# A change to a kernel

A Trainium2 kernel in Tile for eight cores. Each change is traced through the code before it is run; then its result is given, and at the end why.

## The inputs

From the reference program:

~~~python
kernel_name = 'mk_conv_preact_d4_conv_nchw32_r4_824ed0'
~~~

The reference program's inputs, by name, type and shape, before any split over the cores:

~~~text
x: bfloat16 [16, 32, 64, 64]
L0_conv_weights_r: bfloat16 [4, 32, 32, 8, 16]
L0_conv_weights_i: bfloat16 [4, 32, 32, 8, 16]
L1_conv_gain: bfloat16 [1, 6]
L2_conv_weight: bfloat16 [32, 32, 5, 5]
L3_conv_weights: bfloat16 [32, 32, 64, 64]
~~~

## The kernel

This version passes the check below. Parts that the changes do not touch are left out, as marked.

~~~python
import numpy as np
import ml_dtypes
from concourse import mybir
from concourse.libnrt import PhysicalAddress, get_dma_mask_from_physical, logical_to_physical_core_id
BF = mybir.dt.bfloat16
FP = mybir.dt.float32
ALU = mybir.AluOpType
ACT = mybir.ActivationFunctionType
AX = mybir.AxisListType
GROUPS = [list(range(8))]
ALL = ("core_a", "core_b", "hbm")
def input_shard_spec():
# ... lines 13 to 18 left out
def make_consts():
    C, F = {}, {}
    n = np.arange(64)
    th = 2*np.pi*np.outer(n, n)/64
    cos, sin = np.cos(th), np.sin(th)
    e2 = np.eye(2)
    kxs = list(range(14)) + list(range(50, 64))
    def fwd(halves, extra, order, dc):
        blk = {"r": cos, "-r": -cos, "i": -sin, "-i": sin}
        cols = []
        for a in range(2):
            for k in zip(*halves):
                for kk in k:
                    cols += [blk[order[a][0]][kk], blk[order[a][1]][kk]]
        if extra is not None:
            for a in range(2):
                cols += [blk[order[a][0]][extra], blk[order[a][1]][extra]]
        m = np.array(cols).T
        w = m.shape[1] + (2 if dc else 0)
        out = np.zeros((2, 64, 2, w))
        for p in range(2):
            out[p, :, p, :m.shape[1]] = m
            if dc:
                out[p, :, p, -1] = 0.5
                out[1-p, :, p, -1] = -0.5
        return out.reshape(128, 2*w)
    xo = (("i", "r"), ("-r", "i"))
    C["f0"] = fwd((kxs[:14], kxs[14:]), None, xo, True)
    bd = lambda m: np.kron(e2, m)
    il = lambda m: np.kron(m, e2)
    ib = lambda m: np.einsum("ij,bc->ibcj", m, e2).reshape(2*m.shape[0], 2*m.shape[1])
    c16, s16 = cos[:16].T.copy(), sin[:16].T.copy()
    c16z = c16.copy(); c16z[:, 0] = 0
    C["c0"], C["s0"], C["c0z"] = bd(c16), bd(s16), bd(c16z)
    o16 = np.zeros((64, 16)); o16[:, 0] = 1
    C["on0"] = bd(o16)
    C["avg"] = np.full((128, 128), 1/8192)
    C["ident"] = np.eye(128)
    al = np.full((16, 1), 2.0); al[0] = 1
    es = lambda r, i: np.concatenate([il(r), il(i)], 1)
    C["e0r"] = es(al*cos[:16], al*sin[:16])
    C["e0i"] = es(-al*sin[:16], al*cos[:16])
    def fin(cr, ci):
        K = cr.shape[0]
# ... lines 63 to 67 left out
        return np.concatenate(list(out.reshape(4, 4*K, 128)), 1)
    C["g0"] = fin(cos[kxs]/4096, -sin[kxs]/4096)
    q = np.arange(8)
    F8 = [np.ones(8)/np.sqrt(8)]
    fr = [0]
    for k in (1, 2, 3):
        F8 += [np.cos(2*np.pi*k*q/8)/2, np.sin(2*np.pi*k*q/8)/2]
        fr += [k, k]
    F8 += [np.cos(np.pi*q)/np.sqrt(8)]
    fr = np.array(fr + [4])
    B8 = np.kron(np.eye(8), np.array(F8).T)
    C["b1"] = bd(B8)
    C["b2"] = il(B8)
    C["b3"] = il(B8.T)
    hp = lambda m: np.einsum("ij,pq->pijq", m, e2).reshape(128, 128)
    C["b4"] = hp(B8.T)
    C["idp"] = hp(np.eye(64))
# ... lines 85 to 90 left out
    C["sob"] = np.tile(np.concatenate([sm, df], 1)/32, (2, 1))
    C["dw"], C["sw"] = il(df), il(sm)
    C["pavg"] = il(np.kron(np.eye(8), np.ones((8, 8)))/64)
    C["bones"] = il(np.ones((64, 64))/64)
    C["wtm"] = np.repeat(np.kron(np.eye(8), np.ones((8, 1))), 2, 0)
    pad = np.zeros((64, 68))
    for j, s in enumerate([1] + list(range(64)) + [62, 61, 2]):
        pad[s, j] = 1
    C["pad"] = il(pad)
# ... lines 100 to 107 stand in the diff
    C["c3"], C["s3"], C["c3z"], C["c3n"], C["on3"] = ib(cos), ib(sin), ib(c64z), ib(-cos), ib(o64)
    C["e3r"] = es(cos, sin)
    C["e3i"] = es(-sin, cos)
    cr = 2*cos[:32].copy(); cr[0] = 1
    ci = -2*sin[:32]; ci[0] = cos[32]
    g3 = np.zeros((2, 4, 4, 32, 4, 16))
    for o in range(4):
        for i, m in enumerate((cr/4096, ci/4096)):
            g3[i, :, o, :, o] = m.reshape(32, 16, 4).transpose(2, 0, 1)
    C["g3"] = np.concatenate(list(g3.reshape(8, 128, 64)), 1)
    c = np.arange(128) % 32
    F["q"] = (c[:, None]//2 == c[None]//2)/8192.0
    P, NB = 8, 6
    ky = np.arange(P, dtype=np.float32); ky = np.minimum(ky, P-ky)
    kx = np.arange(P//2+1, dtype=np.float32)
    r = np.sqrt(ky[:, None]**2 + kx[None]**2)
    r = np.clip(r/np.float32(np.sqrt(2.0*(P//2)**2)+1e-08), 0, 1).astype(np.float32)
    cen = np.linspace(0, 1, NB).astype(np.float32)
    w = np.maximum(1 - np.abs(r[None]-cen[:, None, None])/np.float32(1/(NB-1)), 0)
    w = w/(w.sum(0, keepdims=True)+1e-8)
    hf = (r >= 0.6).astype(np.float32)
    wk = w[:, fr][:, :, fr]
    hk = hf[fr][:, fr]
    F["mw"] = np.repeat(np.tile(np.transpose(wk, (2, 0, 1)), (8, 1, 1)), 2, 0).reshape(128, 48)
    F["hf"] = np.repeat(np.tile(0.5*hk.T, (8, 1)), 2, 0)
    F["gm"] = (np.arange(128)[:, None] % 32 // 2 == np.arange(16)[None]) * 1.0
    C["ones"] = np.ones((128, 1))
# ... lines 135 to 140 stand in the diff
def kernel(tc, ins, outs):
    nc = tc.nc
    x, out = ins["x"], outs[0]
    C, F = make_consts()
    V, S, T, G = nc.vector, nc.scalar, nc.tensor, nc.gpsimd
    with tc.sbuf_pool(name="sb", bufs=1) as sb, \
         tc.psum_pool(name="ps", bufs=5) as pp, \
         tc.psum_pool(name="pk", bufs=3) as pk, \
         tc.manual_schedule(engines={mybir.EngineType.PE, mybir.EngineType.Activation, mybir.EngineType.DVE}):
        mm, tp = T.matmul, T.transpose
        pid = nc.partition_id()
        def ps():
            return pp.tile([128, 512], FP, name="ps", tag="ps")
        def psb():
            return pp.tile([128, 1024], BF, name="ps", tag="ps")
        def psk():
            return pk.tile([128, 512], FP, name="pk", tag="pk")
        turn = [0]
        def evac(o, i):
            turn[0] += 1
            if turn[0] % 2:
                V.tensor_copy(o, i)
            else:
# ... lines 164 to 173 stand in the diff
            for n in names:
                m = np.zeros((128, C[n].shape[1]), np.float32)
                m[:C[n].shape[0]] = C[n]
                mats.append(m)
            arr = np.concatenate(mats, 1).astype(ml_dtypes.bfloat16)
            d = nc.inline_tensor(arr, name="cst_" + tag)
            t = sb.tile([128, arr.shape[1]], BF, name="cs_" + tag)
            eng.dma_start(out=t[:], in_=d[:, :])
            o = 0
            for n in names:
# ... lines 184 to 197 stand in the diff
            wr = ins["L0_conv_weights_r"][bs].rearrange("b i o x y -> i b (o x y)")
            wi = ins["L0_conv_weights_i"][bs].rearrange("b i o x y -> i b (o x y)")
            for row, ver, w in ((0, 0, wi), (0, 1, wr), (1, 0, wr), (1, 1, wi)):
                lo = hf * 64 + row * 32
                nc.sync.dma_start(out=W0[lo:lo + 32, :, ver].rearrange("i b o z -> i b (o z)"), in_=w)
        Wk = sb.tile([128, 32, 2, 64], BF, name="Wk")
        wv = ins["L3_conv_weights"].rearrange("(a b) c h w -> a h b c w", a=2)
        for c in range(0, 32, 16):
            for a in range(2):
# ... lines 207 to 221 stand in the diff
        S.activation(wq[:], wu[:, 0:1], ACT.Sqrt)
        def busy(n):
            p = psk()
# ... lines 225 to 243 stand in the diff
        def kevac(o, i, eng):
            kturn[0] += 1
            if eng == "V" or (eng is None and kturn[0] % 2):
                V.tensor_copy(o, i)
            else:
                S.copy(o, i)
        YK = sb.tile([128, 2, 132, 32], BF, name="YK", tag="k17")
        def kgen():
            eng = yield
            for c in range(32):
                p = psk()
                mm(p[:, 0:264], lhsT=Wk[:, c].rearrange("p a w -> p (a w)"), rhs=K["fk"], start=True, stop=True)
                kevac(YK[:, :, :, c], p[:, 0:264].rearrange("p (a k) -> p a k", a=2), eng)
                eng = yield
            for kp in range(17):
                p = psk()
                m = 128 if kp < 16 else 64
# ... lines 261 to 271 stand in the diff
        kit = kgen()
        next(kit)
        def ksteps(n, eng=None):
            for _ in range(n):
                kit.send(eng)
        def a2a(dst, src):
            with tc.collective(replica_groups=GROUPS, shared_outs=[dst[:]], sems=1) as cc:
                (recv,) = cc.sems
                cc.remote_dma_broadcast_einops(dst[:], src[:], remote_sem=recv, rearrange="R p S f -> S p R f")
                cc.wait_inc(recv, 16, acquire=[dst[:]])
        def rstd(name, mean, e2, n, eps=1e-5):
            v = sb.tile([128, n], FP, name=name + "_v")
            V.tensor_tensor(v[:], mean, mean, ALU.mult)
            V.scalar_tensor_tensor(v[:], e2, eps, v[:], ALU.add, ALU.subtract)
            r = sb.tile([128, n], FP, name=name + "_r")
            S.activation(r[:], v[:], ACT.Sqrt)
# ... lines 288 to 300 stand in the diff
                for hb in range(16):
                    mm(p[:, 2 * k:2 * k + 2], lhsT=t[:, 4 * hb:4 * hb + 4].rearrange("p h c -> p (h c)"),
                             rhs=K["on2"], start=hb == 0, stop=hb == 15)
            s = sb.tile([128, 4], FP, name=name + "_s")
            V.tensor_copy(s[:], p[:, 0:4])
            p2 = ps()
            mm(p2[:, 0:4], lhsT=Q, rhs=s[:], start=True, stop=True)
            ms = sb.tile([128, 4], FP, name=name + "_ms")
            V.tensor_copy(ms[:], p2[:, 0:4])
            return ms
        def stats1(p, xt, sq, gs):
            for k, t in enumerate((xt, sq)):
                for g in gs:
                    mm(p[:, 16 * k + g:16 * k + g + 1], lhsT=t[:, g], rhs=K["ones"], start=True, stop=True)
        x0f = x0[:].rearrange("p g b w -> p g (b w)")
        busy(10)
        sq0 = sb.tile([128, 16, 128], BF, name="sq0", tag="sq")
        Y0 = sb.tile([128, 114, 32], BF, name="Y0", tag="Y")
        pst = ps()
        def fwd(Y, xt, f, w, gs, eng):
            for g in gs:
                p = ps()
                mm(p[:, 0:2 * w], lhsT=xt[:, g], rhs=f, start=True, stop=True)
                o, i = Y[:, :, 2 * g:2 * g + 2].rearrange("p k c -> p c k"), p[:, 0:2 * w].rearrange("p (c k) -> p c k", c=2)
                if eng[g] == "V":
                    V.tensor_copy(o, i)
                else:
                    S.copy(o, i)
# ... lines 329 to 331 left out
                mm(pst[:, k * 256:(k + 1) * 256].rearrange("p (g b w) -> p g b w", g=16, b=2), lhsT=K["avg"],
                   rhs=tv[:, :, :, 8 * a:8 * a + 8], start=a == 0, stop=a == 7)
        e0 = "SVSVSSVSVSVSVSVS"
        V.tensor_tensor(sq0[:, 0:8], x0f[:, 0:8], x0f[:, 0:8], ALU.mult)
        fwd(Y0, x0f, K["f0"], 114, range(0, 8), e0)
        V.tensor_tensor(sq0[:, 8:16], x0f[:, 8:16], x0f[:, 8:16], ALU.mult)
        stat_mm(0, x0f)
        stat_mm(1, sq0[:])
# ... lines 340 to 347 stand in the diff
        def lhs(Y, col, n):
            return Y[:, col:col + n].rearrange("p k c -> p (k c)")
        for kp in range(14):
            o = pv[:, kp]
            if kp == 0:
                mm(o[0:64], lhsT=lhs(Y0, 0, 2), rhs=K["c0z"], start=True, stop=False)
                mm(o[0:64], lhsT=lhs(Y0, 112, 2), rhs=K["on0"], start=False, stop=False)
                mm(o[0:64], lhsT=lhs(Y0, 56, 2), rhs=K["s0"], start=False, stop=True)
                mm(o[64:128], lhsT=lhs(Y0, 2, 2), rhs=K["c0"], start=True, stop=False)
                mm(o[64:128], lhsT=lhs(Y0, 58, 2), rhs=K["s0"], start=False, stop=True)
            else:
                mm(o, lhsT=lhs(Y0, 4 * kp, 4), rhs=K["c0"], start=True, stop=False)
                mm(o, lhsT=lhs(Y0, 56 + 4 * kp, 4), rhs=K["s0"], start=False, stop=True)
        for b in range(2):
            V.tensor_scalar(X0[:, :, b].rearrange("p s k y -> p k s y"),
                            pv[:, :, b].rearrange("p k (s y) -> p k s y", y=2), r0[:, b:b + 1], None, ALU.mult)
        X0r = sb.tile([128, 8, 56], BF, name="X0r")
        a2a(X0r, X0[:].rearrange("p s b k y -> p s (b k y)"))
# ... lines 366 to 372 stand in the diff
        w0v = W0c[:].rearrange("p k y v o -> p k y (v o)")
        for kp in range(14):
            for y in range(2):
                for hf in range(2):
                    lo = 64 * hf
                    mm(pv0[lo:lo + 64, kp, y],
                             lhsT=w0v[lo:lo + 64, kp, y],
                             rhs=xr[lo:lo + 64, :, kp, y], start=True, stop=True)
        P0 = sb.tile([128, 8, 2, 2, 14], BF, name="P0")
        for y in range(2):
# ... lines 383 to 389 stand in the diff
        for k0 in range(0, 14, 7):
            p = psb()
            for kp in range(k0, k0 + 7):
                tp(p[0:32, (kp - k0) * 128:(kp - k0 + 1) * 128], d0v[:, :, kp], K["ident"])
            pv = p[0:32, 0:896].rearrange("p (k a m) -> p a m k", a=2, m=64)
            for a in range(2):
                evac(t0w[:, a, :, k0:k0 + 7], pv[:, a])
        Vs = sb.tile([112, 8, 2, 128], BF, name="Vs")
        t0f = T0[:].rearrange("p r o a k -> p r (o a k)")
        for q0 in range(0, 8, 2):
            p = ps()
# ... lines 401 to 405 left out
        x1 = sb.tile([128, 16, 128], BF, name="x1")
        x0q = x0[:].rearrange("p (q a) b w -> p a q w b", a=2)
        x1q = x1[:].rearrange("p (q a) (w b) -> p a q w b", a=2, b=2)
        pst = ps()
        sq1 = sb.tile([128, 16, 128], BF, name="sq1", tag="sq")
        for gb in range(2):
            for qh in range(2):
                p = ps()
                for r in range(2):
                    mm(p[:], lhsT=K["g0"][0:112, (2 * r + gb) * 128:(2 * r + gb + 1) * 128],
                             rhs=Vs[:, 4 * qh:4 * qh + 4, r], start=r == 0, stop=r == 1)
                V.tensor_tensor(x1q[:, gb, 4 * qh:4 * qh + 4], p[:].rearrange("p (q w b) -> p q w b", b=2, w=64),
                                x0q[:, gb, 4 * qh:4 * qh + 4], ALU.add)
                gs = slice(8 * qh + gb, 8 * qh + gb + 7, 2)
# ... lines 420 to 430 stand in the diff
        p = ps()
        mm(p[:, 0:64], lhsT=AVF, rhs=sm1[:].rearrange("p k g b -> p (k g b)"), start=True, stop=True)
# ... lines 433 to 484 stand in the diff
        V.tensor_copy(Srb[:], Sr[:])
# ... lines 486 to 499 stand in the diff
        V.scalar_tensor_tensor(mx[:, 2:3], mx[:, 0:1], 1e-6, mx[:, 1:2], ALU.add, ALU.subtract)
# ... lines 501 to 522 stand in the diff
            for j in range(4):
                g = g0 + j
                mm(p[:, 128 * j:128 * j + 128], lhsT=A2[:, 2 * g:2 * g + 2].rearrange("p c h -> p (c h)"), rhs=K["b3"], start=True, stop=True)
            S.copy(A3[:, g0:g0 + 4].rearrange("p g m -> p (g m)"), p[:])
        sq2 = sb.tile([128, 64, 32], BF, name="sq2", tag="sq")
        x2 = sb.tile([128, 68, 32], BF, name="x2")
        for g0 in range(0, 16, 4):
            p = ps()
            for j in range(4):
                g = g0 + j
                mm(p[:, 128 * j:128 * j + 128], lhsT=A3[:, g], rhs=K["b4"], start=True, stop=False)
                mm(p[:, 128 * j:128 * j + 128], lhsT=x1[:, g], rhs=K["idp"], start=False, stop=True)
            (V.tensor_copy if g0 % 8 else S.copy)(x2[:, 1:65, 2 * g0:2 * g0 + 8].rearrange("p h (g c) -> p g h c", c=2),
                                                  p[:].rearrange("p (g h c) -> p g h c", g=4, c=2))
            xs = x2[:, 1:65, 2 * g0:2 * g0 + 8]
            V.tensor_tensor(sq2[:, :, 2 * g0:2 * g0 + 8], xs, xs, ALU.mult)
        for d, s_ in ((0, 2), (65, 63), (66, 62), (67, 3)):
            G.tensor_copy(x2[:, d], x2[:, s_])
        ms2 = stats_w("n2", x2[:, 1:65], sq2[:])
        r2 = rstd("n2", ms2[:, 0:2], ms2[:, 2:4], 2)
        nb2 = sb.tile([128, 2], FP, name="nb2")
        V.scalar_tensor_tensor(nb2[:], ms2[:, 0:2], -1.0, r2[:], ALU.mult, ALU.mult)
        X4 = sb.tile([128, 17, 68, 2], BF, name="X4")
        for i0 in range(0, 17, 3):
            n = min(3, 17 - i0)
            p = ps()
            for j in range(n):
                mm(p[:, 136 * j:136 * j + 136], lhsT=x2[:, 4 * (i0 + j):4 * (i0 + j) + 4].rearrange("p h c -> p (h c)"),
                         rhs=K["pad"], start=True, stop=True)
            pv = p[:, 0:136 * n].rearrange("p (i w b) -> p i w b", b=2, w=68)
# ... lines 553 to 558 stand in the diff
            pv = p[:].rearrange("p (o h r) -> p o h r", h=4, r=4)
            for j in range(4):
                n = 0
                for dib in range(2):
                    for v in range(5):
# ... lines 564 to 580 stand in the diff
            for j in range(8):
# ... lines 582 to 604 stand in the diff
            for j in range(n):
                kp = k0 + j
                o = p[:, 128 * j:128 * j + 128]
                if kp == 0:
                    mm(o[0:64], lhsT=lhs(Y3, 0, 2), rhs=K["c3z"], start=True, stop=False)
                    mm(o[0:64], lhsT=lhs(Y3, 132, 2), rhs=K["on3"], start=False, stop=False)
                    mm(o[0:64], lhsT=lhs(Y3, 64, 2), rhs=K["s3"], start=False, stop=True)
                    mm(o[64:128], lhsT=lhs(Y3, 2, 2), rhs=K["c3"], start=True, stop=False)
                    mm(o[64:128], lhsT=lhs(Y3, 66, 2), rhs=K["s3"], start=False, stop=True)
                elif kp == 16:
                    mm(o[0:64], lhsT=lhs(Y3, 128, 2), rhs=K["s3"], start=True, stop=False)
                    mm(o[0:64], lhsT=lhs(Y3, 130, 2), rhs=K["c3n"], start=False, stop=True)
                else:
                    mm(o, lhsT=lhs(Y3, 4 * kp, 4), rhs=K["c3"], start=True, stop=False)
                    mm(o, lhsT=lhs(Y3, 64 + 4 * kp, 4), rhs=K["s3"], start=False, stop=True)
            m = 64 if k0 == 16 else 128
            pv = p[0:m, 0:128 * n].rearrange("p (j b s k) -> p b s j k", b=2, s=8, k=8)
            V.tensor_scalar(X3[0:m, :, 0, k0:k0 + n], pv[:, 0], r3[0:m, 0:1], None, ALU.mult)
# ... lines 623 to 634 stand in the diff
            pv = p[:].rearrange("p (k w r) -> p k w r", k=4, w=8)
            for j in range(4):
                kp = k0 + j
# ... lines 638 to 644 stand in the diff
        a2a(D3, P3[:].rearrange("p s w b k -> p s (w b k)"))
        busy(2)
        xr = sb.tile([128, 4, 4, 128], BF, name="xr", tag="t1")
        for q in range(4):
            p = psb()
            for hl in range(4):
                tp(p[:, 128 * hl:128 * hl + 128], x3[:, 8 * q:8 * q + 8, hl::4].rearrange("p c h -> p (c h)"), K["ident"])
            evac(xr[:, q].rearrange("p l m -> p (l m)"), p[:, 0:512])
        busy(3)
        d3v = D3[:].rearrange("p r (z k) -> p (r z) k", k=16)
        T3 = sb.tile([128, 2, 32, 2, 16], BF, name="T3")
        for k0 in range(0, 16, 8):
# ... lines 657 to 701 stand in the diff
~~~

## The check

Each version is built for the chip and then run in the instruction-level simulator with its race detector on. The run must end, and the outputs must be finite and agree with the reference within bounds. A version can fail by a data race, a semaphore race, a deadlock, NaN or inf, wrong values, a read of memory that it has not written, or a refusal by the build. The simulator fills memory that was never written with NaN and refuses most reads of bytes that still belong to an earlier tile. Tile gives a tile its slot at its first write; tiles of one tag take their slots in the order in which the code first writes them, while other ready work may be reordered; a deadlock over slots is found when the kernel is built.

## Change 1, to the kernel above

~~~diff
--- before.py
+++ after.py
@@ -100,8 +100,8 @@
     C["on2"] = il(np.ones((64, 1)))
     half = (range(16), range(16, 32))
     C["fk"] = fwd(half, 32, (("-i", "r"), ("r", "i")), False)
-    C["k1"] = bd(np.concatenate([cos, -sin], 1))
-    C["k2"] = bd(np.concatenate([sin, cos], 1))
+    C["k1"] = bd(cos)
+    C["k2"] = bd(sin)
     C["f3"] = fwd(half, 32, xo, True)
     c64z = cos.copy(); c64z[:, 0] = 0
     o64 = np.zeros((64, 64)); o64[:, 0] = 1
@@ -135,6 +135,8 @@
     F["sg"] = np.where(np.arange(128) // 32 % 2 == 0, -1.0, 1.0)[:, None]
     F["bm"] = np.tile(np.eye(2), (64, 1))
     F["avf"] = np.full((128, 128), 1/8192)
+    C["b2n"] = -np.sqrt(8)*C["b2"]
+    F["sob1"] = np.tile(-C["sob"].sum(0, keepdims=True), (128, 1))
     return C, F
 FIRST = ("f0", "avg", "c0", "s0", "c0z", "on0", "fk", "ones")
 SECOND = ("k1", "k2", "ident", "e0r", "e0i", "g0")
@@ -164,10 +166,9 @@
                 S.copy(o, i)
         x0 = sb.tile([128, 16, 2, 64], BF, name="x0")
         xv = x.rearrange("b (g p) h w -> p h g b w", p=2)
-        def load_x(g):
+        for b in range(2):
             for p in range(2):
-                for b in range(2):
-                    (nc.sync if p else nc.scalar).dma_start(out=x0[64 * p:64 * p + 64, g:g + 8, b], in_=xv[p][:, g:g + 8, b])
+                (nc.sync if p else nc.scalar).dma_start(out=x0[64 * p:64 * p + 64, :, b], in_=xv[p][:, :, b])
         K = {}
         def load_consts(names, tag, eng):
             mats = []
@@ -184,14 +185,13 @@
                 K[n] = t[:, o:o + C[n].shape[1]]
                 o += C[n].shape[1]
         load_consts(FIRST, "a", nc.sync)
-        load_x(0)
-        load_x(8)
-        fp = np.concatenate([F["q"], F["mw"], F["hf"], F["gm"], F["sg"], F["bm"], F["avf"]], 1).astype(np.float32)
+        fp = np.concatenate([F["q"], F["mw"], F["hf"], F["gm"], F["sg"], F["bm"], F["avf"], -F["sg"], F["sob1"]], 1).astype(np.float32)
         fd = nc.inline_tensor(fp, name="cst_f")
         ft = sb.tile([128, fp.shape[1]], FP, name="cs_f")
         nc.sync.dma_start(out=ft[:], in_=fd[:, :])
         Q, MW, HF, GM, SG = ft[:, 0:128], ft[:, 128:176], ft[:, 176:184], ft[:, 184:200], ft[:, 200:201]
-        BM, AVF = ft[:, 201:203], ft[:, 203:331]
+        SOB1 = ft[:, 332:460]
+        BM, AVF, SG2 = ft[:, 201:203], ft[:, 203:331], ft[:, 331:332]
         W0 = sb.tile([128, 2, 2, 32, 16], BF, name="W0")
         for hf in range(2):
             bs = slice(0, 4, 3) if hf == 0 else slice(1, 3)
@@ -207,15 +207,16 @@
                 for b in range(2):
                     nc.sync.dma_start(out=Wk[64 * a:64 * a + 64, c:c + 16, b], in_=wv[a][:, b, c:c + 16])
         load_consts(SECOND, "b", nc.sync)
-        load_consts(tuple(n for n in C if n not in FIRST + SECOND), "c", nc.sync)
         V2 = sb.tile([128, 32, 8, 5], BF, name="V2")
         G.memset(V2[:], 0.0)
-        cw = ins["L2_conv_weight"].rearrange("o c u v -> c o (u v)")
-        for hr in range(4):
-            nc.sync.dma_start(
-                out=V2[32 * hr:32 * hr + 32, :, hr:hr + 5, :].rearrange("c o u v -> c o (u v)"), in_=cw)
         gn = sb.tile([128, 6], BF, name="gn")
         nc.sync.dma_start(out=gn[:], in_=ins["L1_conv_gain"][0:1, :].to_broadcast([128, 6]))
+        def late_loads():
+            load_consts(tuple(n for n in C if n not in FIRST + SECOND), "c", nc.scalar)
+            cw = ins["L2_conv_weight"].rearrange("o c u v -> c o (u v)")
+            for hr in range(4):
+                nc.scalar.dma_start(
+                    out=V2[32 * hr:32 * hr + 32, :, hr:hr + 5, :].rearrange("c o u v -> c o (u v)"), in_=cw)
         wu = sb.tile([128, 512], BF, name="wu")
         V.memset(wu[:], 0.0)
         wq = sb.tile([128, 1], FP, name="wq")
@@ -225,19 +226,20 @@
             for _ in range(n):
                 mm(p[:], lhsT=wu[:, 0:128], rhs=wu[:], start=True, stop=True)
         W0c = sb.tile([128, 14, 2, 2, 32], BF, name="W0c")
-        KB = sb.tile([128, 16, 8, 2, 8, 8], BF, name="KB", tag="big")
-        KN = sb.tile([128, 8, 16, 8], BF, name="KN")
+        KB = sb.tile([128, 16, 8, 2, 2, 8, 4], BF, name="KB", tag="big")
+        KN = sb.tile([128, 8, 2, 2, 8, 4], BF, name="KN")
         G.memset(KN[:], 0.0)
-        V.memset(KB[0:64, :, :, 1].rearrange("p k w r m -> p (k w) (r m)"), 0.0)
-        G.memset(KB[64:128, :, :, 0].rearrange("p k w r m -> p (k w) (r m)"), 0.0)
+        V.memset(KB[0:64, 0:12, :, 1].rearrange("p k w v r m -> p (k w) (v r m)"), 0.0)
+        G.memset(KB[0:64, 12:16, :, 1].rearrange("p k w v r m -> p (k w) (v r m)"), 0.0)
+        G.memset(KB[64:128, :, :, 0].rearrange("p k w v r m -> p (k w) (v r m)"), 0.0)
         def relay0():
             for bd, lo, n in ((0, 0, 6), (1, 6, 8)):
                 o = W0c[:, lo:lo + n].rearrange("p k y v o -> p v o k y")
                 i = W0[:, bd, :, :, 0:2 * n].rearrange("p v o (k y) -> p v o k y", y=2)
                 V.tensor_scalar(o[:, 0], i[:, 0], SG, None, ALU.mult)
                 V.tensor_copy(o[:, 1], i[:, 1])
-        Ks = sb.tile([128, 8, 17, 8, 2, 4], BF, name="Ks")
-        G.memset(Ks[64:128, :, 16].rearrange("p s w a v -> p s (w a v)"), 0.0)
+        Ks = sb.tile([128, 8, 17, 8, 4], BF, name="Ks")
+        G.memset(Ks[64:128, :, 16].rearrange("p s w o -> p s (w o)"), 0.0)
         X3 = sb.tile([128, 8, 2, 17, 8], BF, name="X3")
         G.memset(X3[64:128, :, :, 16], 0.0)
         kturn = [0]
@@ -261,11 +263,10 @@
                 for a in range(2):
                     for i, n in ((0, "k1"), (1, "k2")):
                         col = 64 * i + 4 * kp if kp < 16 else 128 + 2 * i
-                        mm(p[0:m, a * 256:(a + 1) * 256], lhsT=YK[:, a, col:col + m // 32].rearrange("p k c -> p (k c)"),
+                        mm(p[0:m, a * 128:(a + 1) * 128], lhsT=YK[:, a, col:col + m // 32].rearrange("p k c -> p (k c)"),
                            rhs=K[n], start=i == 0, stop=i == 1)
-                for a in range(2):
-                    kevac(Ks[0:m, :, kp, :, a].rearrange("p s k v -> p v s k"),
-                          p[0:m, a * 256:(a + 1) * 256].rearrange("p (v s k) -> p v s k", v=4, s=8), eng)
+                kevac(Ks[0:m, :, kp].rearrange("p s k o -> p o s k"),
+                      p[0:m, 0:256].rearrange("p (o s k) -> p o s k", o=4, s=8), eng)
                 eng = yield
             while True:
                 yield
@@ -288,13 +289,16 @@
             V.reciprocal(r[:], r[:])
             return r
         bw = lambda t: t.rearrange("p g (b w) -> p g b w", b=2)
+        out_r = {}
         def rstd_c(name, ms):
             t = sb.tile([128, 4, 16], FP, name=name + "_t")
             V.tensor_tensor(t[:].rearrange("p (k b) g -> p k b g", k=2), ms[:].rearrange("p (k g b) -> p k b g", g=16, b=2),
                             GM.unsqueeze(1).unsqueeze(1).to_broadcast([128, 2, 2, 16]), ALU.mult)
+            yield
             s = sb.tile([128, 4], FP, name=name + "_sel")
             V.tensor_reduce(s[:], t[:], AX.X, ALU.add)
-            return rstd(name, s[:, 0:2], s[:, 2:4], 2)
+            yield
+            out_r[name] = rstd(name, s[:, 0:2], s[:, 2:4], 2)
         def stats_w(name, xt, sq):
             p = ps()
             for k, t in enumerate((xt, sq)):
@@ -340,8 +344,12 @@
         fwd(Y0, x0f, K["f0"], 114, range(8, 14), e0)
         ms0 = sb.tile([128, 64], FP, name="ms0")
         V.tensor_reduce(ms0[:], pst[:].rearrange("p (k w) -> p k w", w=8), AX.X, ALU.add)
-        r0 = rstd_c("n0", ms0)
+        c0 = rstd_c("n0", ms0)
+        next(c0)
         fwd(Y0, x0f, K["f0"], 114, range(14, 16), e0)
+        for _ in c0:
+            pass
+        r0 = out_r["n0"]
         X0 = sb.tile([128, 8, 2, 14, 2], BF, name="X0")
         p = ps()
         pv = p[:, 0:448].rearrange("p (k b y) -> p k b y", b=2, y=16)
@@ -366,7 +374,8 @@
         ksteps(2)
         relay0()
         ksteps(8)
-        busy(3)
+        late_loads()
+        busy(1)
         xr = X0r[:].rearrange("p r (b k y) -> p (r b) k y", k=14, y=2)
         p = ps()
         pv0 = p[:, 0:448].rearrange("p (k y r) -> p k y r", k=14, y=2)
@@ -383,7 +392,8 @@
             evac(P0[:, :, y].rearrange("p s b k -> p k s b"), pv0[:, :, y].rearrange("p k (s b) -> p k s b", b=2))
         D0 = sb.tile([128, 8, 56], BF, name="D0")
         a2a(D0, P0[:].rearrange("p s y b k -> p s (y b k)"))
-        ksteps(18)
+        ksteps(12)
+        busy(2)
         d0v = D0[:].rearrange("p r (z k) -> p (r z) k", k=14)
         T0 = sb.tile([32, 2, 32, 2, 14], BF, name="T0")
         t0w = T0[:].rearrange("p r o a k -> p a (r o) k")
@@ -420,11 +430,18 @@
                 S.activation(sq1[:, gs], x1[:, gs], ACT.Square)
                 if (gb, qh) != (0, 0):
                     stats1(pst, x1, sq1, last)
-                else:
-                    ksteps(2)
+                ksteps(2, "S")
                 last = range(8 * qh + gb, 8 * qh + gb + 7, 2)
-        busy(2)
+        busy(1)
         stats1(pst, x1, sq1, last)
+        ksteps(4, "S")
+        mt = sb.tile([128, 6, 8], FP, name="mt")
+        V.tensor_tensor(mt[:], MW.rearrange("p (n k) -> p n k", k=8), gn[:].unsqueeze(2).to_broadcast([128, 6, 8]), ALU.mult)
+        m0 = sb.tile([128, 8], FP, name="m0")
+        V.tensor_reduce(m0[:], mt[:].rearrange("p n k -> p k n"), AX.X, ALU.add)
+        V.tensor_scalar(m0[:], m0[:], 0.0, None, ALU.max)
+        m1 = sb.tile([128, 8], FP, name="m1")
+        V.tensor_tensor(m1[:], m0[:], HF, ALU.mult)
         sm1 = sb.tile([128, 2, 16, 2], FP, name="sm1")
         V.tensor_tensor(sm1[:], pst[:, 0:32].rearrange("p (k g) -> p k g", k=2).unsqueeze(3).to_broadcast([128, 2, 16, 2]),
                         BM.unsqueeze(1).unsqueeze(1).to_broadcast([128, 2, 16, 2]), ALU.mult)
@@ -433,52 +450,58 @@
         ms1 = sb.tile([128, 64], FP, name="ms1")
         V.tensor_copy(ms1[:], p[:, 0:64])
         r1 = rstd("n1", ms1[:, 0:32], ms1[:, 32:64], 32)
-        nm1 = sb.tile([128, 32], FP, name="nm1")
-        V.scalar_tensor_tensor(nm1[:], ms1[:, 0:32], -1.0, r1[:], ALU.mult, ALU.mult)
         x1n = sb.tile([128, 16, 128], BF, name="x1n")
         wbv = lambda t, g, n: t[:, g:g + n].rearrange("p g (w b) -> p g w b", b=2)
         gb4 = lambda t, g, n: t[:, 2 * g:2 * g + 2 * n].rearrange("p (g b) -> p g b", b=2).unsqueeze(2).to_broadcast([128, n, 64, 2])
-        pe = ps()
-        A1 = sb.tile([128, 32, 64], BF, name="A1", tag="t1")
         def norm_v(g, n):
             V.tensor_tensor(wbv(x1n, g, n), wbv(x1, g, n), gb4(r1[:], g, n), ALU.mult)
-            V.tensor_tensor(wbv(x1n, g, n), wbv(x1n, g, n), gb4(nm1[:], g, n), ALU.add)
-        def norm_s(g, n):
-            for h in range(g, g + n):
-                for b in range(2):
-                    k = 2 * h + b
-                    S.activation(x1n[:, h, b::2], x1[:, h, b::2], ACT.Identity, bias=nm1[:, k:k + 1], scale=r1[:, k:k + 1])
-        gorder = []
-        for j in range(2):
-            norm_v(2 * j, 2)
-            norm_s(10 + 3 * j, 3)
-            gorder += [2 * j, 2 * j + 1, 10 + 3 * j, 11 + 3 * j, 12 + 3 * j]
-        norm_v(4, 3)
-        norm_v(7, 3)
-        gorder += [4, 5, 6, 7, 8, 9]
-        for n, g in enumerate(gorder):
+        def norm_s(g):
+            for b in range(2):
+                k = 2 * g + b
+                S.activation(x1n[:, g, b::2], x1[:, g, b::2], ACT.Copy, scale=r1[:, k:k + 1])
+        pe = ps()
+        norm_v(0, 2)
+        norm_v(2, 2)
+        norm_v(4, 4)
+        norm_v(8, 3)
+        norm_v(11, 2)
+        for g in (13, 14, 15):
+            norm_s(g)
+        mrb = sb.tile([128, 16, 2], FP, name="mrb")
+        V.tensor_tensor(mrb[:], ms1[:, 0:32].rearrange("p (g b) -> p g b", b=2), r1[:].rearrange("p (g b) -> p g b", b=2), ALU.mult)
+        V.tensor_tensor(mrb[:], mrb[:], BM.unsqueeze(1).to_broadcast([128, 16, 2]), ALU.mult)
+        mrs = sb.tile([128, 1], FP, name="mrs")
+        V.tensor_reduce(mrs[:], mrb[:].rearrange("p g b -> p (g b)"), AX.X, ALU.add)
+        mrg = sb.tile([128, 16], FP, name="mrg")
+        V.tensor_reduce(mrg[:], mrb[:], AX.X, ALU.add)
+        mrh = sb.tile([128, 2, 16], BF, name="mrh")
+        V.tensor_copy(mrh[:, 0], mrg[:])
+        V.tensor_tensor(mrh[:, 1], mrg[:], mrh[:, 0], ALU.subtract)
+        for n, g in enumerate((0, 1, 2, 3, 13, 4, 5, 6, 7, 14, 8, 9, 10, 15, 11, 12)):
             mm(pe[:, 0:128], lhsT=x1n[:, g], rhs=K["sob"], start=n == 0, stop=n == 15)
-        p1 = []
-        for g0 in range(0, 16, 4):
-            p = ps()
-            for j in range(4):
-                mm(p[:, 128 * j:128 * j + 128], lhsT=x1n[:, g0 + j], rhs=K["b1"], start=True, stop=True)
-            p1.append(p)
-        p = pe
         xm = sb.tile([128, 128], BF, name="xm")
-        V.tensor_copy(xm[:], p[:, 0:128])
+        V.scalar_tensor_tensor(xm[:], SOB1, mrs[:], pe[:, 0:128], ALU.mult, ALU.add)
         p = psk()
         mm(p[:, 0:64], lhsT=K["dw"], rhs=xm[:, 0:64], start=True, stop=True)
         mm(p[:, 64:128], lhsT=K["sw"], rhs=xm[:, 64:128], start=True, stop=True)
+        p1 = []
+        for g0 in range(0, 16, 4):
+            q = ps()
+            for j in range(4):
+                mm(q[:, 128 * j:128 * j + 128], lhsT=x1n[:, g0 + j], rhs=K["b1"], start=True, stop=True)
+            p1.append(q)
+        A1 = sb.tile([128, 32, 64], BF, name="A1", tag="t1")
+        def a1(k):
+            S.copy(A1[:, 8 * k:8 * k + 8].rearrange("p c h -> p (c h)"), p1[k][:])
         ed = sb.tile([128, 128], FP, name="ed")
         S.activation(ed[:], p[:, 0:128], ACT.Square)
+        a1(0)
         e2 = sb.tile([128, 64], FP, name="e2")
-        for k in range(2):
-            S.copy(A1[:, 8 * k:8 * k + 8].rearrange("p c h -> p (c h)"), p1[k][:])
         V.scalar_tensor_tensor(e2[:], ed[:, 0:64], 1e-6, ed[:, 64:128], ALU.add, ALU.add)
         S.activation(e2[:], e2[:], ACT.Sqrt)
-        for k in range(2, 4):
-            S.copy(A1[:, 8 * k:8 * k + 8].rearrange("p c h -> p (c h)"), p1[k][:])
+        a1(1)
+        a1(2)
+        a1(3)
         Sr = sb.tile([128, 8], FP, name="Sr")
         V.tensor_reduce(Sr[:], e2[:].rearrange("p (t a) -> p t a", a=8), AX.X, ALU.add)
         Srb = sb.tile([128, 8], BF, name="Srb")
@@ -486,14 +509,18 @@
         Sx = sb.tile([128, 8, 8], BF, name="Sx")
         V.tensor_tensor(Sx[:], Srb[:].unsqueeze(2).to_broadcast([128, 8, 8]),
                         K["wtm"].unsqueeze(1).to_broadcast([128, 8, 8]), ALU.mult)
-        p2 = []
-        for c0 in range(0, 32, 8):
-            p = ps()
-            mm(p[:], lhsT=K["b2"], rhs=A1[:, c0:c0 + 8], start=True, stop=True)
-            p2.append(p)
         p = psk()
         mm(p[:, 0:64], lhsT=K["bones"], rhs=Sx[:].rearrange("p a b -> p (a b)"), start=True, stop=True)
         mm(p[:, 64:72], lhsT=K["pavg"], rhs=Srb[:], start=True, stop=True)
+        p2 = []
+        A2 = sb.tile([128, 32, 64], BF, name="A2", tag="t2")
+        for k in range(4):
+            q = ps()
+            mm(q[:], lhsT=K["b2"], rhs=A1[:, 8 * k:8 * k + 8], start=True, stop=False)
+            for i in range(2):
+                mm(q[:].rearrange("p (g z k) -> p g z k", g=4, k=8)[:, :, :, 0], lhsT=K["b2n"],
+                   rhs=mrh[:, i, 4 * k:4 * k + 4].unsqueeze(2).to_broadcast([128, 4, 16]), start=False, stop=i == 1)
+            p2.append(q)
         mx = sb.tile([128, 4], FP, name="mx")
         V.tensor_reduce(mx[:, 0:1], p[:, 0:64], AX.X, ALU.max)
         V.tensor_reduce(mx[:, 1:2], p[:, 0:64], AX.X, ALU.min)
@@ -501,22 +528,12 @@
         V.reciprocal(mx[:, 3:4], mx[:, 2:3])
         ee = sb.tile([128, 8], FP, name="ee")
         V.tensor_scalar(ee[:], p[:, 64:72], mx[:, 1:2], mx[:, 3:4], ALU.subtract, ALU.mult)
-        mt = sb.tile([128, 6, 8], FP, name="mt")
-        V.tensor_tensor(mt[:], MW.rearrange("p (n k) -> p n k", k=8), gn[:].unsqueeze(2).to_broadcast([128, 6, 8]), ALU.mult)
-        m0 = sb.tile([128, 8], FP, name="m0")
-        V.tensor_reduce(m0[:], mt[:].rearrange("p n k -> p k n"), AX.X, ALU.add)
-        V.tensor_scalar(m0[:], m0[:], 0.0, None, ALU.max)
-        m1 = sb.tile([128, 8], FP, name="m1")
-        V.tensor_tensor(m1[:], m0[:], HF, ALU.mult)
         Gm = sb.tile([128, 8, 8], FP, name="Gm")
         V.tensor_tensor(Gm[:], ee[:].unsqueeze(2).to_broadcast([128, 8, 8]), m1[:].unsqueeze(1).to_broadcast([128, 8, 8]), ALU.mult)
         V.tensor_tensor(Gm[:], Gm[:], m0[:].unsqueeze(1).to_broadcast([128, 8, 8]), ALU.add)
-        ksteps(5, "S")
-        A2 = sb.tile([128, 32, 64], BF, name="A2", tag="t2")
+        gmf = Gm[:].rearrange("p a b -> p (a b)").unsqueeze(1).to_broadcast([128, 8, 64])
         for k in range(4):
-            V.tensor_tensor(A2[:, 8 * k:8 * k + 8], p2[k][:].rearrange("p (c h) -> p c h", h=64),
-                            Gm[:].rearrange("p a b -> p (a b)").unsqueeze(1).to_broadcast([128, 8, 64]), ALU.mult)
-        ksteps(4, "S")
+            V.tensor_tensor(A2[:, 8 * k:8 * k + 8], p2[k][:].rearrange("p (c h) -> p c h", h=64), gmf, ALU.mult)
         A3 = sb.tile([128, 16, 128], BF, name="A3", tag="t3")
         for g0 in range(0, 16, 4):
             p = ps()
@@ -553,6 +570,29 @@
             V.tensor_scalar(X4[:, i0:i0 + n, :, 0], pv[:, :, :, 0], r2[:, 0:1], nb2[:, 0:1], ALU.mult, ALU.add)
             S.activation(X4[:, i0:i0 + n, :, 1], pv[:, :, :, 1], ACT.Identity, bias=nb2[:, 1:2], scale=r2[:, 1:2])
         sq3 = sb.tile([128, 32, 64], BF, name="sq3", tag="sq")
+        Kr = sb.tile([128, 8, 17, 8, 4], BF, name="Kr")
+        Kx = sb.tile([128, 8, 17, 8, 4], BF, name="Kx")
+        def k_exchange():
+            a2a(Kr[:].rearrange("p r k w m -> p r (k w m)"), Ks[:].rearrange("p s k w a -> p s (k w a)"))
+            for lo in range(0, 128, 64):
+                for i in range(2):
+                    nc.sync.dma_start(out=Kx[lo + 32 * i:lo + 32 * i + 32].rearrange("p r k w m -> p (r k w m)"),
+                                      in_=Kr[lo + 32 - 32 * i:lo + 64 - 32 * i].rearrange("p r k w m -> p (r k w m)"))
+        def krelay(v, k, n):
+            src = Kx if v else Kr
+            for hf in range(2):
+                ph = slice(64 * hf, 64 * hf + 64)
+                if k == 16:
+                    if hf:
+                        continue
+                    o, i = KN[ph, :, hf, v].rearrange("p w r m -> p r w m"), src[ph, :, 16]
+                else:
+                    o = KB[ph, k:k + n, :, hf, v].rearrange("p k w r m -> p r (k w) m")
+                    i = src[ph, :, k:k + n].rearrange("p r k w m -> p r (k w) m")
+                if v:
+                    V.tensor_scalar(o, i, SG2[ph], None, ALU.mult)
+                else:
+                    V.tensor_copy(o, i)
         x3 = sb.tile([128, 32, 64], BF, name="x3")
         for h0 in range(0, 16, 4):
             p = ps()
@@ -564,17 +604,16 @@
                         mm(pv[:, :, j], lhsT=X4[:, h0 + j + dib, 4 - v:68 - v].rearrange("p w b -> p (w b)"),
                                  rhs=V2[:, :, 4 - 4 * dib:8 - 4 * dib, v], start=n == 0, stop=n == 9)
                         n += 1
-            ksteps(5 if h0 < 8 else 0, "S")
+            if h0 == 0:
+                ksteps(7)
+                k_exchange()
             o = x3[:, :, 4 * h0:4 * h0 + 16]
             V.tensor_tensor(o, p[:].rearrange("p (o h) -> p o h", h=16),
                             x2[:, 1 + 4 * h0:17 + 4 * h0].rearrange("p h c -> p c h"), ALU.add)
             V.tensor_tensor(sq3[:, :, 4 * h0:4 * h0 + 16], o, o, ALU.mult)
-        Kr = sb.tile([128, 8, 17, 8, 8], BF, name="Kr", tag="k17")
-        a2a(Kr[:].rearrange("p r k w m -> p r (k w m)"), Ks[:].rearrange("p s k w a v -> p s (k w a v)"))
-        def krelay(k, n):
-            for hf in range(2):
-                V.tensor_copy(KB[64 * hf:64 * hf + 64, k:k + n, :, hf].rearrange("p k w r m -> p r (k w) m"),
-                              Kr[64 * hf:64 * hf + 64, :, k:k + n].rearrange("p r k w m -> p r (k w) m"))
+            if h0 == 8:
+                krelay(0, 16, 1)
+                krelay(0, 0, 8)
         x3h = sb.tile([128, 16, 128], BF, name="x3h")
         for g0 in range(0, 16, 8):
             p = psb()
@@ -582,23 +621,30 @@
                 tp(p[:, 128 * j:128 * j + 128], x3[:, 2 * (g0 + j):2 * (g0 + j) + 2].rearrange("p c h -> p (c h)"), K["ident"])
             for j in range(0, 8, 4):
                 (V.tensor_copy if j else S.copy)(x3h[:, g0 + j:g0 + j + 4].rearrange("p g m -> p (g m)"), p[:, 128 * j:128 * j + 512])
-        Y3 = sb.tile([128, 134, 32], BF, name="Y3", tag="Y")
         pst = ps()
-        e3 = "SVSVSVSVSSVSSVSS"
-        fwd(Y3, x3h, K["f3"], 134, range(0, 8), e3)
         for k, t in enumerate((x3, sq3)):
             for g in range(16):
                 mm(pst[:, 32 * k + 2 * g:32 * k + 2 * g + 2], lhsT=t[:, 2 * g:2 * g + 2].rearrange("p c h -> p (c h)"),
                    rhs=K["on2"], start=True, stop=True)
         sm3 = sb.tile([128, 64], FP, name="sm3")
+        ms3 = sb.tile([128, 64], FP, name="ms3")
+        Y3 = sb.tile([128, 134, 32], BF, name="Y3", tag="Y")
+        e3 = "SVSVSVSVSVSVSVSS"
+        fwd(Y3, x3h, K["f3"], 134, range(0, 4), e3)
         V.tensor_copy(sm3[:], pst[:, 0:64])
-        p = ps()
-        mm(p[:, 0:64], lhsT=AVF, rhs=sm3[:], start=True, stop=True)
-        ms3 = sb.tile([128, 64], FP, name="ms3")
-        fwd(Y3, x3h, K["f3"], 134, range(8, 12), e3)
-        V.tensor_copy(ms3[:], p[:, 0:64])
-        r3 = rstd_c("n3", ms3)
+        p3 = ps()
+        mm(p3[:, 0:64], lhsT=AVF, rhs=sm3[:], start=True, stop=True)
+        fwd(Y3, x3h, K["f3"], 134, range(4, 8), e3)
+        V.tensor_copy(ms3[:], p3[:, 0:64])
+        fwd(Y3, x3h, K["f3"], 134, range(8, 10), e3)
+        c3 = rstd_c("n3", ms3)
+        next(c3)
+        fwd(Y3, x3h, K["f3"], 134, range(10, 12), e3)
+        next(c3)
         fwd(Y3, x3h, K["f3"], 134, range(12, 16), e3)
+        for _ in c3:
+            pass
+        r3 = out_r["n3"]
         for k0 in range(0, 17, 4):
             n = min(4, 17 - k0)
             p = ps()
@@ -623,12 +669,12 @@
             S.activation(X3[0:m, :, 1, k0:k0 + n], pv[:, 1], ACT.Copy, scale=r3[0:m, 1:2])
         X3r = sb.tile([128, 8, 272], BF, name="X3r")
         a2a(X3r, X3[:].rearrange("p s b k w -> p s (b k w)"))
-        V.tensor_copy(KN[0:64, :, 0:8].rearrange("p w r m -> p r w m"), Kr[0:64, :, 16])
-        for k in range(0, 16, 4):
-            krelay(k, 4)
+        krelay(1, 16, 1)
+        for k in range(0, 16, 8):
+            krelay(1, k, 8)
         busy(8)
         xr3 = X3r[:].rearrange("p r (b k w) -> p (r b) k w", k=17, w=8)
-        kr3 = KB[:].rearrange("p k w a r m -> p k w (a r m)")
+        kr3 = KB[:].rearrange("p k w a v r m -> p k w (a v r m)")
         P3 = sb.tile([128, 8, 8, 2, 16], BF, name="P3", tag="t2")
         for k0 in range(0, 16, 4):
             p = ps()
@@ -638,7 +684,7 @@
                 for w in range(8):
                     mm(pv[:, j, w], lhsT=kr3[:, kp, w], rhs=xr3[:, :, kp, w], start=True, stop=kp > 0)
                     if kp == 0:
-                        mm(pv[:, j, w], lhsT=KN[:, w].rearrange("p r m -> p (r m)"), rhs=xr3[:, :, 16, w], start=False, stop=True)
+                        mm(pv[:, j, w], lhsT=KN[:, w].rearrange("p a v r m -> p (a v r m)"), rhs=xr3[:, :, 16, w], start=False, stop=True)
             for j in range(4):
                 evac(P3[:, :, :, :, k0 + j].rearrange("p s w b -> p w s b"), pv[:, j].rearrange("p w (s b) -> p w s b", b=2))
         D3 = sb.tile([128, 8, 256], BF, name="D3", tag="t3")
@@ -657,45 +703,59 @@
             p = psb()
             for j in range(8):
                 tp(p[:, 128 * j:128 * j + 128], d3v[:, :, k0 + j], K["ident"])
-            pv = p[:].rearrange("p (k a o r) -> p r a o k", a=2, o=32, r=2)
+            pv = p[:].rearrange("p (k a r o) -> p r a o k", a=2, o=32, r=2)
             for r in range(2):
                 evac(T3[:, r, :, :, k0:k0 + 8].rearrange("p o a k -> p a o k"), pv[:, r])
         U3 = sb.tile([128, 8, 2, 128], BF, name="U3")
         t3f = T3[:].rearrange("p r o a k -> p r (o a k)")
         of = sb.tile([128, 4, 2, 4, 64], BF, name="of")
-        for q in range(4):
-            p = ps()
+        pf = [None]
+        def inverse(q, j):
+            if j == 0:
+                pf[0] = ps()
+            p = ps()
+            for r, e in ((0, "e3r"), (1, "e3i")):
+                mm(p[:, 0:256], lhsT=t3f[:, r, 128 * (2 * q + j):128 * (2 * q + j) + 128], rhs=K[e], start=r == 0, stop=r == 1)
+            S.copy(U3[:, 2 * q + j].rearrange("p r w -> p (r w)"), p[:, 0:256])
+        def final(q, j):
+            p = pf[0]
+            for hl in range(4):
+                for r in range(2):
+                    mm(p[64 * j:64 * j + 64, 128 * hl:128 * hl + 128], lhsT=K["g3"][:, (4 * r + hl) * 64:(4 * r + hl) * 64 + 64],
+                       rhs=U3[:, 2 * q + j, r], start=r == 0, stop=r == 1)
+        def finish(q, lo, hi):
+            V.tensor_tensor(of[lo:hi, q].rearrange("p b l w -> p l w b"),
+                            pf[0][lo:hi].rearrange("p (l w b) -> p l w b", l=4, b=2),
+                            xr[lo:hi, q].rearrange("p l (w b) -> p l w b", b=2), ALU.add)
+        inverse(0, 0)
+        final(0, 0)
+        finish(0, 0, 64)
+        inverse(0, 1)
+        final(0, 1)
+        finish(0, 64, 128)
+        for q in range(1, 4):
             for j in range(2):
-                for r, e in ((0, "e3r"), (1, "e3i")):
-                    mm(p[:, j * 256:(j + 1) * 256], lhsT=t3f[:, r, 128 * (2 * q + j):128 * (2 * q + j) + 128], rhs=K[e],
-                       start=r == 0, stop=r == 1)
-            V.tensor_copy(U3[:, 2 * q].rearrange("p r w -> p (r w)"), p[:, 0:256])
-            S.copy(U3[:, 2 * q + 1].rearrange("p r w -> p (r w)"), p[:, 256:512])
-            p = ps()
-            for hl in range(4):
-                for j in range(2):
-                    for r in range(2):
-                        mm(p[64 * j:64 * j + 64, 128 * hl:128 * hl + 128], lhsT=K["g3"][:, (4 * r + hl) * 64:(4 * r + hl) * 64 + 64],
-                           rhs=U3[:, 2 * q + j, r], start=r == 0, stop=r == 1)
-            V.tensor_tensor(of[:, q].rearrange("p b l w -> p l w b"), p[:].rearrange("p (l w b) -> p l w b", l=4, b=2),
-                            xr[:, q].rearrange("p l (w b) -> p l w b", b=2), ALU.add)
+                inverse(q, j)
+                final(q, j)
+            finish(q, 0, 128)
         every = sb.tile([128, 4, 7, 512], BF, name="every", tag="big")
         ov = out.rearrange("b (q c) (h l) w -> q (c h) b (l w)", q=4, l=4)
-        with tc.collective(replica_groups=GROUPS, shared_outs=[every[:]], sems=4) as cc:
-            for q in range(4):
+        chunks = [(0, 0, 64), (0, 64, 128), (1, 0, 128), (2, 0, 128), (3, 0, 128)]
+        with tc.collective(replica_groups=GROUPS, shared_outs=[every[:]], sems=5) as cc:
+            for n, (q, lo, hi) in enumerate(chunks):
                 for arm in tc.SwitchCoreId([mybir.EngineType.Pool], n=512):
                     rank = arm.logical % 8
                     base = arm.logical - rank
                     at = [logical_to_physical_core_id(base + r, arm.node_id_4) for r in range(8)]
                     if rank:
                         pa = PhysicalAddress.from_phys(at[0], node_id=arm.node_id_4)
-                        cc.remote_dma(every[:, q, rank - 1], of[:, q].rearrange("p b l w -> p (b l w)"),
-                                      remote_sem=cc.sems[q], pid=pa.pnc, routing_id=pa.rid,
+                        cc.remote_dma(every[lo:hi, q, rank - 1], of[lo:hi, q].rearrange("p b l w -> p (b l w)"),
+                                      remote_sem=cc.sems[n], pid=pa.pnc, routing_id=pa.rid,
                                       dma_engine_mask=get_dma_mask_from_physical(arm.pa.phys, at[0]))
                     else:
-                        cc.wait_entry_barrier(synchronizes=[every[:, q]])
-                        cc.wait_inc(cc.sems[q], sum(bin(get_dma_mask_from_physical(a, at[0])).count("1") for a in at[1:]),
-                                    acquire=[every[:, q]])
+                        cc.wait_entry_barrier(synchronizes=[every[lo:hi, q]])
+                        cc.wait_inc(cc.sems[n], sum(bin(get_dma_mask_from_physical(a, at[0])).count("1") for a in at[1:]),
+                                    acquire=[every[lo:hi, q]])
                 with tc.If(pid == 0):
-                    nc.sync.dma_start(out=ov[q][:, 0:2], in_=of[:, q].rearrange("p b l w -> p b (l w)"))
-                    nc.sync.dma_start(out=ov[q][:, 2:16], in_=every[:, q].rearrange("p r (b f) -> p (r b) f", b=2))
+                    nc.sync.dma_start(out=ov[q][lo:hi, 0:2], in_=of[lo:hi, q].rearrange("p b l w -> p b (l w)"))
+                    nc.sync.dma_start(out=ov[q][lo:hi, 2:16], in_=every[lo:hi, q].rearrange("p r (b f) -> p (r b) f", b=2))
~~~

### Trace

1. Hunks in the diff's order.
 - Constants: `k1`, `k2` narrow to 128 columns; `b2n`, `sob1` and `-F["sg"]` are added.
 - Loads: `x0` in four DMAs; the "c" constants and `V2` move into `late_loads` on the ACT queue.
 - `KB`, `KN`, `Ks` get new shapes; the memsets are split.
 - `kgen` writes `Ks` once per kp.
 - `rstd_c` becomes a generator.
 - The `ksteps` counts change in several places.
 - The mean of norm 1 is taken out of `x1n` and added back through `SOB1`, `mrs`, `mrh`, `b2n`.
 - `Kr` leaves tag `k17`; `Kx`, `k_exchange` and a new `krelay` appear.
 - The norm 3 order, the transpose view of `D3`, the inverse/final stages and the last collective (five sems) change.

2. Columns of `ft`: 128+48+8+16+1+2+128 = 331, so `SG2` is 331:332 and `SOB1` 332:460. `sob` is [128,128], and its column sum tiled gives [128,128]. The slices match.

3. Space. `Ks` goes from 17408 to 8704 bytes; `Kr` and `Kx` add 17408; tag `k17` drops from 17408 to 16896. `KB` (32768) and `KN` (2048) keep their size. Growth is about 8.3 KiB. Adding the printed tiles gives about 201 thousand bytes against roughly 212992 usable (224 KiB less the 16 KiB scratch, as the Trainium skill's SBUF page states). The margin exceeds 5 KiB.

4. Are late constants used before loading? `late_loads()` runs before `D0`. Before it only FIRST and SECOND names are used. `b1`, `sob`, `pad`, `on2`, `f3` come later. `V2` is memset before its DMA, and Tile orders the two. This closes.

5. Is the second kernel version right when rebuilt from the first? Columns for `fk` are (-Im part, r), then (r, i). With cos and sin, row 0 is -Im and row 1 is Re. The old second half gave (Re, Im). `Kx` swaps the two 32-row blocks of each 64, giving (Re, -Im). `SG2` is +1 on row 0 and -1 on row 1, giving (Re, Im). Correct. A DMA does the partition move, so no engine lane crosses.

6. New column order. `(a v r m)` is 2·2·8·4 = 128, so `P3` rows are (hf, version, channel). The transpose view changes from `a o r` to `a r o` with o=32 = 4·rank+m. It matches. `KN` is filled only on rows 0:64, hf 0, as before; the rest is memset zero.

7. Norm 1 algebra. B8's DC column sums to √8 over a block and the other columns to 0. The omitted term in A1 is therefore -√8·mr at k=0. `b2n` = -√8·b2 contracts `mrh` over (w b), and `BM` picks b = partition mod 2. The output `[:, :, :, 0]` is [128,4,16], as is the broadcast rhs. hi+lo in bf16 keeps the mean. `xm` adds `SOB1*mrs` with one PSUM tensor input, which is legal. The groups 0–12 on V and 13–15 on S cover all 16.

8. PSUM slots. `pe` plus four `p1` is five, the size of pool `ps`. `p2[0]` can take the slot of `pe`, and the later ones follow `a1(0)` onward. The `bones` matmul needs `Sx`, which needs the Sqrt that ACT issues after only `a1(0)`. No cycle appears.

9. Does `kgen` still finish before `Ks` is read? It needs 32 steps for c and 17 for kp, 49 sends in all; the first `next(kit)` only reaches the first `yield`.
 Before the change the printed calls are 2, 8, 18, 2 (only at (0,0)), 5, 4, 5, 5: the total is 49, exactly enough.
 After it: `ksteps(2)`, `ksteps(8)` make 10; `ksteps(12)` makes 22; `ksteps(2, "S")` now stands outside the `if` and runs on four trips, making 30; `ksteps(4, "S")` makes 34; `ksteps(7)` at h0 == 0 makes 41. The 5 and 4 near `Gm` and the 5+5 in the convolution loop are deleted.
 Lines 401 to 405, in a four-trip loop, are left out; a call of `ksteps(2)` there would supply the other 8, but no printed line shows one, and the old printed total needs none.

10. Consequence on the printed lines: 32 sends fill `YK`, and nine run kp 0 to 8. `Ks[0:m, :, kp]` for kp 9 to 15 is never written, and kp 16 has only the memset on rows 64:128. Immediately after, `k_exchange()` runs `a2a(Kr..., Ks[:]...)`, which reads the whole of `Ks`. No `ksteps` comes later, and the `while True: yield` tail neither completes nor reports anything. At kp = 9 each rank reads bytes that were never written.
 The filler would then enter `Kr`, `Kx`, `KB` and the matmuls for k0 = 8 and 12, and through `KN` the kp 0 product as well.

11. Norm 3. `c3` is advanced twice, then drained; `out_r["n3"]` is set in the drain, before `r3` is used. `c0` is advanced once, then drained, and `out_r["n0"]` is likewise set before `r0` is used.

12. Tail. `final(0, 1)` writes rows 64:128 of the bank whose rows 0:64 `finish(0, 0, 64)` reads. The Trainium skill's PSUM page states that different quadrants of a bank do not collide, and Tile tracks both accesses anyway. The five chunks each have their own semaphore, `cc.sems[n]`, and disjoint rows or q of `every`. `every` takes the `big` slot after the last read of `KB`. This closes.

13. Weighing. Layouts, algebra, slots and the tail close. The one open fault is the step count: 41 of 49 in the printed lines, certain on every schedule if the hidden loop body adds nothing. It is met first at the exchange of `Ks`, a read of never-written bytes; NaN downstream is its later form. The remaining doubt is the five unseen lines. The forecast is a failure by reading memory that was never written.

Verdict before the run: it reads memory that it has not written, or goes out of bounds (chance of passing: 39 in 100).

### Result

The version read memory that it had not written, or went out of bounds.

~~~text
concourse.bass_interp.WorkerFailure: Worker process crashed during simulation: 3 (exit code 1), 8 (exit code 1)
Worker 3 raised RuntimeError: Attempt to read data for sbuf tensor Ks_156 (id: 19) accessed memory that's partially uninitialized
(The other workers' errors are in this exception's `raised`, and on stderr.)
~~~

## Trying a fix

Steps 9 and 10 found it: worker 3 names `Ks_156`, read with 41 of 49 sends made. `ksteps(7)` must become 15. The same slip: `krelay(0, 0, 8)` has no partner for k 8 to 15, so `KB` version 0 stays unwritten there; `krelay(0, 8, 8)` supplies it.

~~~diff
--- before.py
+++ after.py
@@ -606,5 +606,5 @@
                         n += 1
             if h0 == 0:
-                ksteps(7)
+                ksteps(15)
                 k_exchange()
             o = x3[:, :, 4 * h0:4 * h0 + 16]
@@ -615,4 +615,5 @@
                 krelay(0, 16, 1)
                 krelay(0, 0, 8)
+                krelay(0, 8, 8)
         x3h = sb.tile([128, 16, 128], BF, name="x3h")
         for g0 in range(0, 16, 8):
~~~

Sends now total 49, so kp 0 to 16 fill `Ks` before `k_exchange()`. The two version 0 relays and the two version 1 relays cover all sixteen kp of `KB`. No slot is added; the eight extra steps turn over the three `pk` slots, whose evacuations wait on nothing later. The remaining risk is a race or a value fault behind the exchange, in code that has not yet run; it is moderate. Chance of passing: 82 in 100.

The patched version passed the check.

The run confirms that the two hunks together pass; neither was tested alone, and nothing was run on a chip. The patch cures both faults, since the missing `Ks` and `KB` values are now computed. It gives up spreading: 15 steps stand between the first convolution matmuls and their evacuation. Some could stand earlier, for instance after `stats_w("n2", ...)`. The totals 41 and 49 count printed calls; lines 401 to 405 are unseen.

## Why change 1 failed

The deciding rule is the check's ban on reading memory that was never written; the count of steps comes from the code. Before the change, the printed `ksteps` calls added up to exactly what `kgen` needs, and the exchange of `Ks` stood after all of them.

On the printed lines of change 1 nothing writes kp 9 to 15 of `Ks`, nor rows 0:64 of kp 16, of which only rows 64:128 are memset. A chip would send stale bytes into `Kr`, `Kx` and the products, so it would be harmed (not run).

The same rule covers the relay: without `krelay(0, 8, 8)`, `KB[0:64, 8:16, :, 0, 0]` and `KB[64:128, 8:16, :, 1, 0]` have no writer, yet the matmuls over `kr3` read them. Before the change one loop, `for k in range(0, 16, 4)`, relayed all sixteen kp. This second fault is read from the code: the first one stopped the run before it could show, and no run had it alone.

The trace in hindsight. The forecast was right, and its cause too. Steps 9 and 10 decided it.

Step 13 is false: "The one open fault is the step count". `krelay` with v 0 was called only for kp 16 and kp 0 to 7; steps 5 and 6 checked the layout without counting these calls. The patched version does not have that fault.

Step 9 left lines 401 to 405 open; the result shows that they do not supply the missing 8 sends, though not that they hold none. The claims of steps 3 and 8 on space and slots held, since the version was built and ran until the read of `Ks`. The tail of step 12 was not shown sound by that run; the patched version keeps those lines unchanged and passes.

To carry over. When a change moves the calls that advance a generator, or splits a relay copy into ranges, add up the steps against the loop's trips and the ranges against every index that later code reads.
